# A change to a kernel

A Trainium2 kernel in raw Bass. Each change is traced through the code before it is run; then its result is given, and at the end why.

## The inputs

From the reference program:

~~~python
kernel_name = 'mk_seq_postln_d1_jaxref_r8_9f8425'
~~~

The reference program's inputs, by name, type and shape:

~~~text
L0_attn_hidden_states: float32 [8, 512, 128]
L0_attn_Wq: float32 [128, 512]
L0_attn_Wk: float32 [128, 64]
L0_attn_Wv: float32 [128, 64]
L0_attn_Wo: float32 [256, 128]
L0_ffn_wqkv: float32 [2, 128, 1536]
L0_ffn_q_scale: float32 [2, 64]
L0_ffn_k_scale: float32 [2, 64]
L0_ffn_wo: float32 [2, 512, 128]
L0_ffn_ln_g: float32 [2, 128]
L0_ffn_ln_b: float32 [2, 128]
L0_ffn_w1: float32 [2, 128, 682]
L0_ffn_b1: float32 [2, 682]
L0_ffn_w2: float32 [2, 341, 128]
L0_ffn_b2: float32 [2, 128]
~~~

## The kernel

This version passes the check below. Parts that the changes do not touch are left out, as marked.

~~~python
from contextlib import ExitStack
import concourse.bass as bass
from concourse import mybir
ALU = mybir.AluOpType
ACT = mybir.ActivationFunctionType
F32 = mybir.dt.float32
F32R = mybir.dt.float32r
BF16 = mybir.dt.bfloat16
I32 = mybir.dt.int32
AX_X = mybir.AxisListType.X
P = 128
B, S, C = 8, 512, 128
TT = S // P
LN_EPS = 1e-5
H, KV, D = 8, 2, 32
G = H // KV
NQK = (H + KV) * D
NQKV = NQK + KV * D
RD = D // 4
SPLIT = 3 * D
SM_SCALE = float(D) ** -0.5
LAYERS, LH, LD, W = 2, 8, 64, 64
INNER = LH * LD
PAIRS = LH // 2
KW = W + P
# ... lines 26 to 28 left out
HT = (HID + P - 1) // P
# ... lines 30 to 33 left out
    def __init__(self, sem, per, lead=1, unit=1):
        self.sem, self.per, self.lead, self.unit = sem, per, lead, unit
    def at(self, n, k):
        return n * (self.per * self.unit) + (self.lead * self.per + k) * self.unit
    def past(self, n, k, back=1):
        return n * (self.per * self.unit) + ((self.lead - back) * self.per + k) * self.unit
class Chain:
    def __init__(self, engine, sig, n, passed=None):
        self.engine, self.sig, self.n, self.count, self.passed = engine, sig, n, 0, passed
    def add(self, instruction):
# ... lines 44 to 50 left out
    def __call__(self, instruction):
        self.add(instruction)
        self.settle()
def rsqrt_step(dve, chain, k, out, x, tmp, least):
# ... lines 55 to 58 left out
    elif k == 1:
        step = dve.tensor_scalar(y.bitcast(I32), half.bitcast(I32), 1, None, ALU.logical_shift_right)
    elif k == 2:
        step = dve.tensor_scalar(z.bitcast(I32), y.bitcast(I32), -1.0, 1597463007.0, ALU.mult, ALU.add)
    elif k == 3:
        step = dve.tensor_scalar(half, half, -0.5, None, ALU.mult)
    elif (k - 4) % 3 == 0:
        step = dve.tensor_tensor(y, z, z, ALU.mult)
    elif (k - 4) % 3 == 1:
        step = dve.tensor_tensor(y, y, half, ALU.mult)
    else:
        step = dve.scalar_tensor_tensor(out=out if k == RSQRT_LINKS - 1 else z, in0=y, scalar=1.5, in1=z,
                                        op0=ALU.add, op1=ALU.mult)
    chain.add(step)
RSQRT_LINKS = 4 + 3 * 3
def layernorm_parts(dve, link, src, out, stats, mv, rstd, tmp):
    def statistics():
        for t in range(TT):
            link.add(dve.bn_stats(stats[:, t, :], src[:, t, :]))
        link.settle_apart()
        for t in range(TT):
            link.add(dve.bn_aggr(mv[:, t, :], stats[:, t, :]))
    def deviation(first=0, end=RSQRT_LINKS):
        if first == 0:
            link.settle()
            link.add(dve.tensor_scalar(rstd[:, 0, :], mv[:, :, 1], LN_EPS, None, ALU.add))
# ... lines 85 to 88 left out
    def result():
        for t in range(TT):
            link.add(dve.tensor_scalar(out[:, t, :], src[:, t, :], mv[:, t, 0:1], rstd[:, 1, t:t + 1],
                                       ALU.subtract, ALU.mult))
# ... lines 93 to 95 left out
    for part in layernorm_parts(*args):
        part()
LAYERNORM_LINKS = 3 * TT + 1 + RSQRT_LINKS
def global_attention_block(nc, io, xtok, xs, ident):
    with ExitStack() as ctx:
        def sb(name, shape, dt=F32):
            return ctx.enter_context(nc.sbuf_tensor(name, shape, dt))
        signals = []
        def signal(name, per, lead=1, unit=1):
            s = Signal(ctx.enter_context(nc.semaphore(name)), per, lead, unit)
            signals.append(s)
            return s
# ... lines 108 to 113 stand in the diff
        HEAD += [("gate", 1)] + [("turn", h) for h in range(3, H)]
        NP = len(HEAD)
        PIECE = {piece: k for k, piece in enumerate(HEAD)}
        FIRST_TURN = PIECE["turn", H]
        SLOTS = {
            0: [(0, ("turn", 6)), None, (0, ("turn", 7))],
            1: [(1, ("xT", 0)), (1, ("qkv", 0)), (1, ("qkv", 1))],
            2: [(1, ("qkv", 2)), (1, ("qkv", 3)), (1, ("gate", 0))],
            3: [None, None, None],
            4: [None, (1, ("turn", H)), (1, ("turn", H + 1))],
            5: [(1, ("turn", 0)), (1, ("turn", 1)), (1, ("turn", 2))],
            6: [(1, ("gate", 1)), (1, ("turn", 3)), None],
            7: [(1, ("turn", 4)), (1, ("turn", 5)), None],
# ... lines 127 to 131 left out
        wgate = sb("a_wgate", [P, H * D])
        wo = sb("a_wo", [P, KV, C])
# ... lines 134 to 139 left out
        q3 = sb("a_q3", [P, TT, NH, SPLIT])
        qT = sb("a_qT", [P, H, S], F32R)
        kT = [sb(f"a_kT{p}", [P, KV, S], F32R) for p in range(2)]
        v = sb("a_v", [P, KV, TT, D])
        nmax = sb("a_nmax", [P, H, TT])
        probs = sb("a_probs", [P, KV, G, TT, S])
        gate = [sb(f"a_gate{p}", [P, KV, S]) for p in range(2)]
# ... lines 147 to 150 left out
        og = sb("a_og", [P, KV, S])
# ... lines 152 to 162 left out
        head_read = signal("head_read", NP)
        gate_ready = signal("gate_ready", KV)
        split_link = signal("split_link", 7)
        dup_ready = signal("dup_ready", 2)
        s_done = signal("s_done", 2 * H)
        max_ready = signal("max_ready", 2 * H)
        mrow_done = signal("mrow_done", H)
        mrow_ready = signal("mrow_ready", H)
        st_done = signal("st_done", H * TT)
        exp_ready = signal("exp_ready", H * TT)
        pv_done = signal("pv_done", KV * TT)
        outs_ready = signal("outs_ready", 2 * KV)
        rden_link = signal("rden_link", 3 * KV, lead=2)
        v_ready = signal("v_ready", KV, lead=2)
        og_ready = signal("og_ready", KV)
# ... lines 178 to 189 left out
        def before(n, p, j, cur, prev):
            return (n, p, j - 1, cur) if j else (n - 1, 1 - p, H - 1, prev)
        def slot_piece(n, p, j, slot, cur, nxt):
            if SLOTS[j][slot] is None:
                return None
            ahead, piece = SLOTS[j][slot]
            if not (nxt if ahead else cur):
                return None
            return n + ahead, (p + ahead) % 2, piece
        def first_pieces():
            return [x for x in HEAD if x not in (("turn", 6), ("turn", 7))]
        block = ctx.enter_context(nc.Block())
        @block.sync
        def _(sp):
# ... lines 204 to 207 left out
            sp.dma_start(ident[:], io["ident"]).then_inc(consts_in, 16)
            sp.dma_start(wqkv[:, 0:H * D], io["wq"][:, 0:H * D]).then_inc(consts_in, 16)
            sp.dma_start(wqkv[:, H * D:NQK], io["wk"]).then_inc(consts_in, 16)
            sp.dma_start(wqkv[:, NQK:NQKV], io["wv"]).then_inc(consts_in, 16)
            sp.dma_start(wgate[:], io["wq"][:, H * D:2 * H * D]).then_inc(consts_in, 16)
# ... lines 213 to 221 left out
        def _(pool):
            pool.memset(ones32[:], 1.0).then_inc(consts_set, 1)
            for p in range(2):
                pool.wait_ge(consts_set, p + 1)
                pool.memset(kT[p][SPLIT:SPLIT + 1, :, :].bitcast(F32), 1.0).then_inc(consts_set, 1)
            pool.wait_ge(consts_set, SETS - 1)
            pool.memset(xs[:], 0.0).then_inc(consts_set, 1)
            def duplicate(n):
                pool.wait_ge(split_link.sem, split_link.at(n, 5))
                pool.sem_inc(passed, 1)
                pool.tensor_copy(q3[:, :, 0:H, D:2 * D], q3[:, :, 0:H, 0:D]).then_inc(dup_ready.sem, 1)
                pool.tensor_copy(q3[:, :, H:NH, 2 * D:], q3[:, :, H:NH, 0:D]).then_inc(dup_ready.sem, 1)
            def gated(n, g):
                pool.wait_ge(rden_link.sem, rden_link.at(n, 3 * g + 3))
                pool.wait_ge(wo_done.sem, wo_done.past(n, 1))
                pool.tensor_tensor(og[:, g, :], outs[:], rden[:], ALU.mult).then_inc(og_ready.sem, 1)
            def keep_v(n, p, g):
                pool.wait_ge(pv_done.sem, pv_done.past(n, (g + 1) * TT))
                pool.wait_ge(head_read.sem, head_read.at(n, PIECE["qkv", TT - 1] + 1))
# ... lines 241 to 243 left out
                if prev:
                    gated(n - 1, 0)
                if cur:
                    keep_v(n, p, 0)
                if nxt:
                    duplicate(n + 1)
                if prev:
                    gated(n - 1, 1)
                if cur:
                    keep_v(n, p, 1)
            over_batches(pool, lambda n, p: duplicate(n), batch, batch)
        @block.tensor
# ... lines 256 to 276 stand in the diff
                else:
                    if k == FIRST_TURN:
# ... lines 279 to 285 stand in the diff
                    pe.wait_ge(head_read.sem, head_read.at(n, PIECE["turn", 5] + 1))
                    pe.wait_ge(max_ready.sem, max_ready.past(n, 2 * H))
                else:
                    pe.wait_ge(max_ready.sem, max_ready.at(n, 2 * h + half))
                if h >= 6 and half == 0:
                    pe.wait_ge(head_read.sem, head_read.at(n, PIECE["turn", h] + 1))
                for t in range(2):
                    q = (2 * half + t) * P
                    last = pe.matmul(ps[:, S_BANK + t, :], qT[0:SPLIT, h, q:q + P], kT[p][0:SPLIT, h // G, :],
                                     start=True, stop=True)
                last.then_inc(s_done.sem, 1)
            def max_row(n, h):
# ... lines 298 to 303 left out
                for t in range(TT):
                    last = pe.transpose(ps[0:1, TAIL_BANK, t * P:(t + 1) * P], nmax[:, h, t:t + 1], ident[:])
                last.then_inc(mrow_done.sem, 1)
            def scores_t(n, p, h, tiles):
                if tiles[0] == 0:
                    pe.wait_ge(mrow_ready.sem, mrow_ready.at(n, h + 1))
                for t in tiles:
                    i = h * TT + t
                    pe.wait_ge(exp_ready.sem, exp_ready.at(n, i - NST + 1))
                    pe.matmul(ps[:, ST_BANK + i % NST, :], kT[p][0:SPLIT + 1, h // G, t * P:(t + 1) * P],
                              qT[0:SPLIT + 1, h, :], start=True, stop=True).then_inc(st_done.sem, 1)
            def weighted(n, p, g, t):
# ... lines 316 to 322 left out
                for j in range(G):
                    last = pe.matmul(ps[D * j:D * (j + 1), DEN_BANK, :], ones32[:],
                                     probs[:, g, j, t, :], start=(t == 0), stop=(t == TT - 1))
                last.then_inc(pv_done.sem, 1)
            def out_project(n):
                pe.wait_ge(og_ready.sem, og_ready.at(n, KV))
                pe.wait_ge(mrow_ready.sem, mrow_ready.at(n + 1, 5) if n_has_next(n) else mrow_ready.at(n, H))
                for t in range(TT):
                    for g in range(KV):
                        last = pe.matmul(ps[:, TAIL_BANK, t * C:(t + 1) * C], og[:, g, t * P:(t + 1) * P], wo[:, g, :],
                                         start=(g == 0), stop=(g == KV - 1))
                last.then_inc(wo_done.sem, 1)
            def n_has_next(n):
                return not (isinstance(n, int) and n == B - 1)
            def turn_result(n):
                pe.wait_ge(norm_link.sem, norm_link.at(n, norm_link.per - 1))
                pe.wait_ge(mrow_ready.sem, mrow_ready.at(n + 1, 7) if n_has_next(n) else mrow_ready.at(n, H))
                for t in range(TT):
                    last = pe.transpose(ps[:, TAIL_BANK, t * P:(t + 1) * P], y[:, t, :], ident[:])
                last.then_inc(xn_turned.sem, 1)
            def batch(n, p, cur, nxt, prev):
                for j in range(H):
                    bn, bp, bh, has_before = before(n, p, j, cur, prev)
                    def slot(i):
                        if x := slot_piece(n, p, j, i, cur, nxt):
                            piece(*x)
# ... lines 349 to 357 left out
                                weighted(n - back, (p + back) % 2, g, t)
                    if has_before:
                        scores_t(bn, bp, bh, [0, 1])
                    if cur:
                        scores(n, p, j, 1)
                    slot(1)
                    if has_before:
                        scores_t(bn, bp, bh, [2, 3])
                    slot(2)
                    if j == 5 and prev:
                        out_project(n - 1)
                    if j == 7 and prev:
# ... lines 370 to 384 stand in the diff
                    act.wait_ge(v_ready.sem, v_ready.past(n, KV, 2))
                    out = act.copy(qkv[p][:, i, :], bank[:, 0:NQKV])
                elif kind == "gate":
# ... lines 388 to 397 stand in the diff
                    i = h * TT + t
                    act.wait_ge(st_done.sem, st_done.at(n, i + 1))
                    if h % G == 0 and t == 0:
                        act.wait_ge(pv_done.sem, pv_done.past(n, (h // G + 1) * TT))
                    act.activation(probs[:, h // G, h % G, t, :], ps[:, ST_BANK + i % NST, :], ACT.Exp,
                                   scale=SM_SCALE).then_inc(exp_ready.sem, 1)
            def batch(n, p, cur, nxt, prev):
                for j in range(H):
                    bn, bp, bh, has_before = before(n, p, j, cur, prev)
                    def slot(i):
                        if x := slot_piece(n, p, j, i, cur, nxt):
                            read_piece(*x)
                    if has_before:
                        act.wait_ge(mrow_done.sem, mrow_done.at(bn, bh + 1))
                        act.copy(qT[SPLIT:SPLIT + 1, bh, :], ps[0:1, TAIL_BANK, :]).then_inc(mrow_ready.sem, 1)
# ... lines 413 to 416 left out
                    if j in OUT_COPY and prev:
                        g = OUT_COPY[j]
                        act.wait_ge(pv_done.sem, pv_done.at(n - 1, (g + 1) * TT))
                        act.wait_ge(og_ready.sem, og_ready.at(n - 1, g))
                        act.copy(dens[:], ps[:, DEN_BANK, :]).then_inc(outs_ready.sem, 1)
                    if has_before:
                        exponentials(bn, bh, [2, 3])
                    if j in OUT_COPY and prev:
                        act.copy(outs[:], ps[:, O_BANK, :]).then_inc(outs_ready.sem, 1)
                    slot(2)
                    if j == 7 and prev:
                        act.wait_ge(xn_turned.sem, xn_turned.at(n - 1, 1))
                        act.copy(xs[0:64, n - 1, 0:S], ps[0:64, TAIL_BANK, :]).then_inc(xs_ready.sem, 1)
# ... lines 430 to 436 stand in the diff
        def _(dve):
            dve.wait_ge(consts_in, CONSTS)
            dve.wait_ge(xtok_in, 16)
            dve.wait_ge(consts_set, SETS)
            def maxima(n, h, half):
                dve.wait_ge(s_done.sem, s_done.at(n, 2 * h + half + 1))
                if half == 0:
                    dve.wait_ge(mrow_done.sem, mrow_done.past(n, h + 1))
                dve.tensor_reduce(nmax[:, h, 2 * half:2 * half + 2], ps[:, S_BANK:S_BANK + 2, :], AX_X,
                                  ALU.max, negate=True).then_inc(max_ready.sem, 1)
            def rotate(n, p, split):
                dve.wait_ge(head_read.sem, head_read.at(n, PIECE["qkv", TT - 1] + 1))
# ... lines 449 to 452 left out
                split.add(dve.tensor_tensor(rot[:, 0], heads[:, :, :, 0:RD], cos, ALU.mult))
                split.add(dve.tensor_tensor(rot[:, 1, :, :, 0:hr], heads[:, :, :, hr:RD], sin[:, :, :, 0:hr], ALU.mult))
                split(dve.tensor_tensor(rot[:, 1, :, :, hr:RD], heads[:, :, :, 0:hr], sin[:, :, :, hr:RD], ALU.mult))
                split.add(dve.tensor_tensor(heads[:, :, :, 0:RD], rot[:, 0], rot[:, 1], ALU.add))
            def high_parts(n, p, split):
                dve.wait_ge(head_done.sem, head_done.past(n, NP))
                split.settle()
                split.add(dve.tensor_copy(q3[:, :, :, 0:D].bitcast(F32R),
                                          qkv[p][:, :, 0:NQK].rearrange("p t (h d) -> p t h d", d=D)))
            def low_parts(n, p, split):
                heads = qkv[p][:, :, 0:NQK].rearrange("p t (h d) -> p t h d", d=D)
                split.settle()
                split.add(dve.tensor_tensor(q3[:, :, H:NH, D:2 * D].bitcast(F32R), heads[:, :, H:NH, :],
# ... lines 466 to 476 stand in the diff
                    dve.wait_ge(outs_ready.sem, outs_ready.at(n, 2 * g + 2))
                    dve.wait_ge(og_ready.sem, og_ready.at(n, g))
                chain.add(dve.reciprocal(rden[:, cols], dens[:, cols]))
            def gates(n, p, chain, g):
                chain.settle()
                chain.add(dve.scalar_tensor_tensor(out=rden[:], in0=rden[:], scalar=0.5, in1=gate[p][:, g, :],
                                                   op0=ALU.mult, op1=ALU.mult))
            def residual(n, norm):
                dve.wait_ge(wo_done.sem, wo_done.at(n, 1))
                dve.wait_ge(xn_turned.sem, xn_turned.past(n, 1))
                dve.wait_ge(norm_link.sem, norm_link.past(n, norm_link.per))
                norm(dve.tensor_tensor(y[:], ps[:, TAIL_BANK, :].rearrange("p (t c) -> p t c", c=C),
                                       xtok[:, bass.ds(n * TT, TT), :], ALU.add))
            def batch(n, p, cur, nxt, prev):
# ... lines 491 to 494 left out
                for j in range(H):
                    for half in range(2):
# ... lines 497 to 503 left out
                        if nxt:
                            if (j, half) == (2, 1):
                                rotate(n + 1, 1 - p, split)
                            if (j, half) == (3, 0):
                                silu(n + 1, 1 - p, 0)
# ... lines 509 to 511 left out
                            if (j, half) == (6, 0):
                                silu(n + 1, 1 - p, 1)
                        if prev:
                            if (j, half) == (5, 1):
                                residual(n - 1, norm)
                                statistics()
                            if (j, half) == (6, 0):
                                deviation(0, 6)
                            if (j, half) == (6, 1):
                                deviation(6)
                            if (j, half) == (7, 0):
                                result()
                                norm.add(dve.tensor_copy(xtok[:, bass.ds((n - 1) * TT, TT), :], y[:]))
            def head(n, p):
                split = Chain(dve, split_link, n, passed)
                rotate(n, p, split)
# ... lines 528 to 534 stand in the diff
        def sb(name, shape, dt=F32):
            return ctx.enter_context(nc.sbuf_tensor(name, shape, dt))
        signals = []
        def signal(name, per, lead=1, unit=1):
            s = Signal(ctx.enter_context(nc.semaphore(name)), per, lead, unit)
            signals.append(s)
# ... lines 541 to 546 stand in the diff
        NP = len(HEAD)
        PIECE = {piece: k for k, piece in enumerate(HEAD)}
        FIRST_TURN = PIECE["turn", 1, 0]
        LATE = [("turn", 1, PAIRS - 1), ("turn", 0, PAIRS - 1)]
        SLOTS = {0: [(0, x) for x in LATE]}
        for step, pieces in ((1, [0, 1]), (2, [2]), (3, [3, 4]), (4, [5]), (5, [6, 7]), (6, [8]), (7, [9]), (8, [10]), (9, [11])):
            SLOTS[step] = [(1, HEAD[i]) for i in pieces]
        SLOTS |= {13 + a: [(1, ("turn", 1, a)), (1, ("turn", 0, a))] for a in range(PAIRS - 1)}
        OUT_STEP = 4
        T_LAG, O_LAG = 3, 4
        COS_STEP, NORM_STEP, ROT_STEP, NORMS = 3, 6, 4, 4
        ROTATED = [3 * (k + 1) for k in range(TT)] + [3 * TT + 4 * (k + 1) for k in range(TT)]
        wqkv = sb("b_wqkv", [P, 3 * INNER])
        wo = sb("b_wo", [P, PAIRS, C])
# ... lines 561 to 570 left out
        qk = sb("b_qk", [P, TT, 2, INNER])
# ... lines 572 to 578 left out
        qT = sb("b_qT", [P, PAIRS, S])
        kT = sb("b_kT", [P, PAIRS, W + S])
# ... lines 581 to 587 left out
        oT = sb("b_oT", [P, PAIRS, S])
# ... lines 589 to 607 left out
        proj_read = signal("b_proj_read", 3 * TT)
# ... lines 609 to 613 left out
        kT_ready = signal("b_kT_ready", PAIRS)
        qT_ready = signal("b_qT_ready", PAIRS)
        s_done = signal("b_s_done", NU)
        max_ready = signal("b_max_ready", NU)
# ... lines 618 to 624 left out
        oT_ready = signal("b_oT_ready", PAIRS)
# ... lines 626 to 653 left out
        def slot_pieces(n, p, u, cur, nxt):
            return [(n + ahead, (p + ahead) % 2, piece) for ahead, piece in SLOTS.get(u, [])
                    if (nxt if ahead else cur)]
        early = [x for x in HEAD if x not in LATE]
# ... lines 658 to 691 left out
        def _(pool):
            for p in range(2):
                pool.memset(v[p][:, 0, :], 0.0).then_inc(consts_set, 1)
            pool.memset(kT[:, :, 0:W], 0.0).then_inc(consts_set, 1)
# ... lines 696 to 698 left out
            pool.tensor_copy(identb[:], ident[:]).then_inc(consts_cast, 1)
# ... lines 700 to 704 left out
            def cosines(n, k):
                j, t = k // TT, k % TT
                pool.wait_ge(proj_read.sem, proj_read.at(n, PIECE["proj", t, j] + 1))
                x, r = (a[:, t, j, :].rearrange("p (h d) -> p h d", d=LD) for a in (qk, rot))
                pool.wait_ge(rot_link.sem, rot_link.past(n, ROTATED[k]))
                pool.tensor_tensor(r, x, tab[:, t, j, 0:1, :].to_broadcast([P, LH, LD]),
                                   ALU.mult).then_inc(cos_ready.sem, 1)
            def normalise(n, u):
                pool.wait_ge(rden_ready.sem, rden_ready.at(n, u + 1))
                pool.sem_inc(passed, 1)
                for r in range(2):
                    p_u = probs[:, u % NPB, r, W:W + KW]
                    pool.tensor_scalar(p_u, p_u, rden[:, u, r:r + 1], None, ALU.mult).then_inc(norm_ready.sem, 1)
# ... lines 718 to 737 left out
            with pool.Fori(0, LAYERS) as l:
# ... lines 739 to 741 left out
                for j in range(2):
                    s = qs[:, j:j + 1, :].to_broadcast([P, TT, LD])
                    pool.tensor_tensor(tab[:, :, j, 0, :], xpos[:, :, j, 0, :], s, ALU.mult).then_inc(tab_ready.sem, 1)
                    pool.tensor_tensor(tab[:, :, j, 1, 0:hd], xpos[:, :, j, 1, 0:hd], s[:, :, hd:LD], ALU.mult).then_inc(tab_ready.sem, 1)
                    pool.tensor_tensor(tab[:, :, j, 1, hd:LD], xpos[:, :, j, 1, hd:LD], s[:, :, 0:hd], ALU.mult).then_inc(tab_ready.sem, 1)
# ... lines 747 to 759 left out
                    pool.tensor_copy(hc[p][0:64, :], xs[0:64, n, 0:S]).then_inc(f_copied.sem, 1)
                    pool.tensor_copy(hc[p][64:P, :], xs[64:P, n, 1:S + 1]).then_inc(f_copied.sem, 1)
        SETS = 4
        @block.tensor
        def _(pe):
            pe.wait_ge(consts_cast, 2)
            pe.wait_ge(consts_set, SETS)
            def head_bank_free(n, k):
                kind, i, j = HEAD[k - 1]
                if kind == "proj":
                    pe.wait_ge(proj_read.sem, proj_read.at(n, k))
                elif i:
# ... lines 772 to 784 stand in the diff
                    if name in FIRST_AFTER_OUT:
                        pe.wait_ge(x_added.sem, x_added.past(n, 2, 2))
                    last = pe.matmul(bank, hT[:, i * P:(i + 1) * P], wqkv[:, j * INNER:(j + 1) * INNER],
                                     start=True, stop=True)
                else:
                    if k == FIRST_TURN:
                        pe.wait_ge(rot_link.sem, rot_link.at(n, rot_link.per))
                    for t in range(TT):
                        last = pe.transpose(bank[:, t * P:(t + 1) * P], qk[:, t, i, j * P:(j + 1) * P], ident[:])
                last.then_inc(head_done.sem, 1)
            def scores(n, p, u):
                a, t = u // TT, u % TT
                if t == 0:
                    pe.wait_ge(kT_ready.sem, kT_ready.at(n, a + 1))
                    pe.wait_ge(qT_ready.sem, qT_ready.at(n, a + 1))
# ... lines 800 to 803 left out
                for r in range(2):
                    rows = slice(LD * r, LD * r + LD)
                    pe.matmul(ps[:, 2 * (u % 2) + r, 0:KW], qT[rows, a, t * P:(t + 1) * P], kT[rows, a, t * P:t * P + KW],
                              start=True, stop=False)
                for r in range(2):
                    last = pe.matmul(ps[:, 2 * (u % 2) + r, 0:KW], identb[:], maskb[:, 0 if t == 0 else 1, :],
                                     start=False, stop=True)
                last.then_inc(s_done.sem, 1)
            def turn_probs(n, u):
# ... lines 813 to 817 left out
                for r in range(2):
                    for m in range(2):
                        last = pe.transpose(ps[:, PT_BANK + u % 2, (2 * r + m) * P:(2 * r + m + 1) * P],
                                            probs[:, u % NPB, r, m * P:(m + 1) * P], ident[:])
                last.then_inc(p_turned.sem, 1)
            def weighted(n, p, u):
# ... lines 824 to 831 left out
                for r in range(2):
                    h = 2 * a + r
                    last = pe.matmul(ps[LD * r:LD * r + LD, O_BANK, t * P:(t + 1) * P], v[p][W:P, t, h * LD:(h + 1) * LD],
                                     pT[W:P, u % 2, r, 0, :], start=False, stop=True)
                last.then_inc(pv_done.sem, 1)
            def out_project(n, after):
                pe.wait_ge(oT_ready.sem, oT_ready.at(n, PAIRS))
                if after is not None:
                    head_bank_free(n + 2, after)
                else:
                    pe.wait_ge(qT_ready.sem, qT_ready.at(n, PAIRS))
                for a in range(PAIRS):
                    last = pe.matmul(ps[:, HEAD_BANK, :], wo[:, a, :], oT[:, a, :], start=(a == 0), stop=(a == PAIRS - 1))
                last.then_inc(wo_done.sem, 1)
            FIRST_AFTER_OUT = [SLOTS[OUT_STEP + 1][0][1]]
            def batch(n, b, p, cur, nxt, prev):
                for u in range(NU):
                    pieces = slot_pieces(n, p, u, cur, nxt)
                    if cur:
                        scores(n, p, u)
                    for x in pieces[:1]:
                        piece(*x)
                    ln, lp, lu, there = lagged(n, p, u, T_LAG, cur, prev)
                    if there:
                        turn_probs(ln, lu)
                    for x in pieces[1:]:
                        piece(*x)
                    ln, lp, lu, there = lagged(n, p, u, O_LAG, cur, prev)
                    if there:
                        weighted(ln, lp, lu)
                    if u == OUT_STEP and prev:
# ... lines 863 to 869 stand in the diff
                        turn_probs(n - 1, u - T_LAG + NU)
                    if u < O_LAG:
                        weighted(n - 1, 1 - p, u - O_LAG + NU)
                out_project(n - 1, None)
            def turn_h(n):
                pe.wait_ge(hc_ready.sem, hc_ready.at(n, 1))
                pe.wait_ge(hg_ready.sem, hg_ready.past(n, 1))
                for t in range(TT):
                    last = pe.transpose(ps[:, 0, t * P:(t + 1) * P], hc[0][:, t * P:(t + 1) * P], ident[:])
                last.then_inc(hc_turned.sem, 1)
            def turn_hn(n):
                pe.wait_ge(ln_link.sem, ln_link.at(n, ln_link.per))
                for t in range(TT):
                    last = pe.transpose(ps[:, 0, t * P:(t + 1) * P], hn[0][:, t, :], ident[:])
                last.then_inc(hn_turned.sem, 1)
            def up(n):
                pe.wait_ge(hg_ready.sem, hg_ready.at(n, 1))
                for i in range(HT):
                    m = HSIZE[i]
                    for a in (1, 0):
                        bank = 1 + 2 * i + a
                        pe.wait_ge(mid_ready.sem, mid_ready.past(n, i + 1))
                        pe.matmul(ps[0:m, bank, :], w1[:, a * HID + i * P:a * HID + i * P + m], hg[:],
                                  start=True, stop=True).then_inc(up_done.sem, 1)
            def down(n):
                for i in range(HT):
# ... lines 896 to 899 left out
                    last = pe.matmul(ps[:, 7, :], w2[0:m, i, :], mid[0:m, i, :], start=(i == 0), stop=(i == HT - 1))
                last.then_inc(down_done.sem, 1)
# ... lines 902 to 911 left out
            with pe.Fori(0, LAYERS) as l:
# ... lines 913 to 922 left out
                pe.wait_ge(oT_ready.sem, oT_ready.at(l * B + B - 1, PAIRS))
                pe.sem_inc(passed, 1)
                over_ffn(pe, l, ffn_first, ffn)
            pe.wait_ge(mid_ready.sem, mid_ready.at(LAYERS * B - 1, HT))
            pe.wait_ge(hg_ready.sem, hg_ready.at(LAYERS * B - 1, 1))
            pe.sem_inc(passed, 1)
            with pe.Fori(0, B // 2) as m:
                for p in range(2):
                    n = m * 2 + p
                    pe.wait_ge(f_copied.sem, f_copied.at(n, 2))
                    pe.wait_ge(f_link.sem, f_link.past(n, 1, 2))
                    for t in range(TT):
                        last = pe.transpose(ps[:, p, t * P:(t + 1) * P], hc[p][:, t * P:(t + 1) * P], ident[:])
                    last.then_inc(f_turned.sem, 1)
# ... lines 937 to 960 stand in the diff
                if u >= NPB:
                    act.wait_ge(p_turned.sem, p_turned.at(n, u - NPB + 1))
                else:
                    act.wait_ge(p_turned.sem, p_turned.past(n, u - NPB + 1 + NU))
                for r in range(2):
                    h = 2 * a + r
                    act.activation(probs[:, u % NPB, r, W:W + KW], ps[:, 2 * (u % 2) + r, 0:KW],
                                   ACT.Exp, scale=rn[p][:, t, 0, h:h + 1], bias=bias[:, u, r:r + 1],
                                   accum_out=den[:, u, r:r + 1]).then_inc(exp_ready.sem, 1)
            def copy_pT(n, u):
                act.wait_ge(p_turned.sem, p_turned.at(n, u + 1))
# ... lines 972 to 975 left out
                act.copy(pT[:, u % 2].rearrange("p r m q -> p (r m q)"), ps[:, PT_BANK + u % 2, :]).then_inc(pT_ready.sem, 1)
            def copy_oT(n, a):
                act.wait_ge(pv_done.sem, pv_done.at(n, (a + 1) * TT))
                act.wait_ge(wo_done.sem, wo_done.past(n, 1))
                act.copy(oT[:, a, :], ps[:, O_BANK, :]).then_inc(oT_ready.sem, 1)
# ... lines 981 to 985 left out
                if there and lu % TT == TT - 1:
                    copy_oT(ln, lu // TT)
            def batch(n, b, p, cur, nxt, prev):
                for u in range(NU):
                    pieces = slot_pieces(n, p, u, cur, nxt)
                    for x in pieces[:1]:
                        read_piece(*x)
                    if cur:
                        exponentials(n, p, u)
                    for x in pieces[1:]:
                        read_piece(*x)
# ... lines 997 to 1003 stand in the diff
                        copy_pT(n - 1, u - T_LAG + NU)
                copy_oT(n - 1, PAIRS - 1)
            def scale_h(n):
                act.wait_ge(hn_turned.sem, hn_turned.at(n, 1))
                act.wait_ge(up_done.sem, up_done.past(n, 2 * HT))
                act.activation(hg[:], ps[:, 0, :], ACT.Identity, scale=cols[:, LNG:LNG + 1],
                               bias=cols[:, LNB:LNB + 1]).then_inc(hg_ready.sem, 1)
            def ffn(n, b, nxt):
                for i in range(HT):
                    m = HSIZE[i]
                    act.wait_ge(up_done.sem, up_done.at(n, 2 * i + 1))
# ... lines 1015 to 1024 left out
        def _(dve):
# ... lines 1026 to 1028 left out
            def squares(n, k):
                t, j = k // 2, k % 2
                dve.wait_ge(sq_ready.sem, sq_ready.at(n, k + 1))
                dve.tensor_reduce(ss[:, t, j, :], sq[:, j, :].rearrange("p (h d) -> p h d", d=LD), AX_X,
                                  ALU.add).then_inc(ss_ready.sem, 1)
            def norms(n, p, link, k):
# ... lines 1035 to 1039 left out
                elif k == RSQRT_LINKS:
                    link.settle()
                    link.add(dve.tensor_scalar(rn[p][:, :, 0, :], rn[p][:, :, 0, :], QK_SCALE, None, ALU.mult))
            def rotate(n, link, k, between):
                j, t = k // TT, k % TT
                x, r, a = (z.rearrange("p (h d) -> p h d", d=LD) for z in (qk[:, t, j, :], rot[:, t, j, :], part[:]))
# ... lines 1046 to 1048 left out
                dve.wait_ge(proj_read.sem, proj_read.at(n, PIECE["proj", t, j] + 1))
                link.add(dve.tensor_tensor(a[:, :, 0:hd], x[:, :, hd:LD], sin[:, :, 0:hd], ALU.mult))
                link.add(dve.tensor_tensor(a[:, :, hd:LD], x[:, :, 0:hd], sin[:, :, hd:LD], ALU.mult))
# ... lines 1052 to 1054 left out
                link.add(dve.tensor_tensor(x, r, a, ALU.add))
            def scale_keys(n, p, link, k):
                t = k - TT
                x = qk[:, t, 1, :].rearrange("p (h d) -> p h d", d=LD)
                nrm = rn[p][:, t, 1, :].rearrange("p (h o) -> p h o", o=1).to_broadcast([P, LH, LD])
                dve.wait_ge(rn_link.sem, rn_link.at(n, RSQRT_LINKS))
                link.settle()
                link.add(dve.tensor_tensor(x, x, nrm, ALU.mult))
            def maxima(n, u):
                dve.wait_ge(s_done.sem, s_done.at(n, u + 1))
                b2 = 2 * (u % 2)
                dve.tensor_reduce(nmax[:, u, :], ps[:, b2:b2 + 2, 0:KW], AX_X, ALU.max, negate=True).then_inc(max_ready.sem, 1)
            def biases(n, p, u):
                a, t = u // TT, u % TT
                dve.wait_ge(max_ready.sem, max_ready.at(n, u + 1))
                dve.wait_ge(rn_link.sem, rn_link.at(n, rn_link.per))
                dve.tensor_tensor(bias[:, u, :], nmax[:, u, :], rn[p][:, t, 0, 2 * a:2 * a + 2], ALU.mult).then_inc(bias_ready.sem, 1)
            def denominators(n, u):
# ... lines 1073 to 1082 stand in the diff
                    x = xs[64 * r:64 * r + 64, b, r:r + S]
                    dve.tensor_tensor(x, ps[64 * r:64 * r + 64, HEAD_BANK, :], x, ALU.add).then_inc(x_added.sem, 1)
            def batch(n, b, p, cur, nxt, prev):
                rn_chain, rot_chain = linker(rn_link, n + 1), linker(rot_link, n + 1)
                for u in range(NU):
                    def norm_step(i):
                        k = (u - NORM_STEP) * NORMS + i
                        if nxt and 0 <= k <= RSQRT_LINKS:
                            norms(n + 1, 1 - p, rn_chain, k)
                    if cur:
                        maxima(n, u)
                    norm_step(0)
# ... lines 1095 to 1103 left out
                    for xn, xp, (kind, i, j) in slot_pieces(n, p, u, cur, nxt):
                        if kind == "proj" and j < 2:
                            squares(xn, 2 * i + j)
                        if kind == "turn" and not i:
                            copy_qT(xn, j)
# ... lines 1109 to 1112 left out
                    else:
                        norm_step(2)
                    norm_step(3)
            def head(n, b, p):
                for k in range(2 * TT):
                    squares(n, k)
                chain = linker(rn_link, n)
                for k in range(RSQRT_LINKS + 1):
                    norms(n, p, chain, k)
                chain = linker(rot_link, n)
                for k in range(2 * TT):
                    rotate(n, chain, k, lambda: None)
# ... lines 1125 to 1131 stand in the diff
            def layernorm(n):
                dve.wait_ge(hc_turned.sem, hc_turned.at(n, 1))
                dve.wait_ge(hn_turned.sem, hn_turned.past(n, 1))
                layernorm_steps(dve, linker(ln_link, n), ps[:, 0, :].rearrange("p (t c) -> p t c", c=C), hn[0], stats,
                                mv, rstd, lnsmall)
            def ffn(n, b, nxt):
                if nxt:
                    layernorm(n + 1)
                for i in range(HT):
                    m = HSIZE[i]
                    dve.wait_ge(gelu_ready.sem, gelu_ready.at(n, i + 1))
                    dve.wait_ge(up_done.sem, up_done.at(n, 2 * i + 2))
                    dve.wait_ge(down_done.sem, down_done.past(n, 1))
                    dve.scalar_tensor_tensor(out=mid[0:m, i, :], in0=ps[0:m, 1 + 2 * i, :], scalar=cols[0:m, B1A + i:B1A + i + 1],
                                             in1=gelu[0:m, i, :], op0=ALU.add, op1=ALU.mult).then_inc(mid_ready.sem, 1)
                dve.wait_ge(down_done.sem, down_done.at(n, 1))
                dve.wait_ge(hc_ready.sem, hc_ready.at(n, 1))
                for r in range(2):
                    rows = slice(64 * r, 64 * r + 64)
                    x = xs[rows, b, r:r + S]
                    dve.scalar_tensor_tensor(out=x, in0=ps[rows, 7, :], scalar=cols[rows, B2:B2 + 1], in1=x,
                                             op0=ALU.add, op1=ALU.add).then_inc(x_out.sem, 1)
# ... lines 1154 to 1160 left out
            with dve.Fori(0, B // 2) as m:
                for p in range(2):
# ... lines 1163 to 1166 left out
                    link(dve.tensor_tensor(hn[p][:], ps[:, p, :].rearrange("p (t c) -> p t c", c=C),
                                           xtok[:, bass.ds(n * TT, TT), :], ALU.add))
                    layernorm_steps(dve, link, hn[p], hn[p], stats, mv, rstd, lnsmall)
def build(nc, io):
    with ExitStack() as ctx:
        ident = ctx.enter_context(nc.sbuf_tensor("ident_sb", [P, P], F32))
        xtok = ctx.enter_context(nc.sbuf_tensor("xtok", [P, B * TT, C], F32))
        xs = ctx.enter_context(nc.sbuf_tensor("xs", [P, B, XW], F32))
        global_attention_block(nc, io, xtok, xs, ident)
        ffn_block(nc, io, xtok, xs, ident)
def shape_constants():
# ... lines 1178 to 1188 left out
    power = (t - f(S // 2)) / f(W // 2)
# ... lines 1190 to 1195 left out
    i, j = np.arange(P)[:, None], np.arange(KW)[None, :] - W
    seen = (j <= i) & (j >= i - W)
    mask = np.stack([np.where(seen & (j >= 0), 0, MASKED), np.where(seen, 0, MASKED)], 1).astype(f)
    return {"rope": rope, "xpos": xpos, "mask": mask, "ident": np.eye(P, dtype=f)}
# ... lines 1200 to 1214 left out
    for at, name in ((LNG, "L0_ffn_ln_g"), (LNB, "L0_ffn_ln_b"), (B2, "L0_ffn_b2")):
# ... lines 1216 to 1225 left out
~~~

## The check

Each version is built for the chip and then run in the instruction-level simulator with its race detector on. The run must end, and the outputs must be finite and agree with the reference within bounds. A version can fail by a data race, a semaphore race, a deadlock, NaN or inf, wrong values, a read of memory that it has not written, or a refusal by the build. The simulator fills memory that was never written with NaN and refuses most reads of bytes that still belong to an earlier tile. The race detector takes semaphore waits and drains, with what follows from them, as order. Queue order serves between TensorE's matmuls and transposes, except in the row-tile case below; on another engine it does not order a compute instruction's write after an earlier compute instruction's read, whatever the distance. It also counts as data races, when nothing orders them, two engines on one PSUM bank and 32-partition quadrant, reads included; two matmuls from different row tiles of one tiling mode into one bank and quadrant; and two Pool instructions in which different Q7 cores both read or both write the same 16 partitions, the cores being counted from each operand's start partition. A wait on an engine's compute instruction covers its earlier compute instructions. Most reads of SBUF or PSUM bytes last written under another tensor's name are refused, padding included.

## Change 1, to the kernel above

~~~diff
--- before.py
+++ after.py
@@ -108,6 +108,7 @@
         ps = ctx.enter_context(nc.psum_tensor("ps_a", [P, 8, 512], F32))
         S_BANK, ST_BANK, HEAD_BANK, O_BANK, DEN_BANK, TAIL_BANK = 0, 2, 4, 5, 6, 7
         NST = 2
+        FIRST_BANKS = [HEAD_BANK, 0, 1, 2, 3]
         NH = H + KV
         HEAD = [("xT", 0)] + [("qkv", t) for t in range(TT)] + [("gate", 0)]
         HEAD += [("turn", H + g) for g in range(KV)] + [("turn", h) for h in range(3)]
@@ -256,21 +257,24 @@
         def _(pe):
             pe.wait_ge(consts_in, CONSTS)
             pe.wait_ge(consts_set, SETS)
-            def piece(n, p, name):
+            def piece(n, p, name, banks=(HEAD_BANK,)):
                 kind, i = name
                 k = PIECE[name]
-                bank = ps[:, HEAD_BANK, :]
-                if k:
-                    pe.wait_ge(head_read.sem, head_read.at(n, k))
-                    if HEAD[k - 1][0] == "gate":
-                        pe.wait_ge(gate_ready.sem, gate_ready.at(n, HEAD[k - 1][1] + 1))
-                else:
+                bank = ps[:, banks[k % len(banks)], :]
+                last_one = k - len(banks)
+                if last_one >= 0:
+                    pe.wait_ge(head_read.sem, head_read.at(n, last_one + 1))
+                    if HEAD[last_one][0] == "gate":
+                        pe.wait_ge(gate_ready.sem, gate_ready.at(n, HEAD[last_one][1] + 1))
+                elif k == 0:
                     pe.wait_ge(head_read.sem, head_read.past(n, NP))
                 if kind == "xT":
                     pe.wait_ge(x_loaded.sem, x_loaded.at(n, 1))
                     for t in range(TT):
                         last = pe.transpose(bank[:, t * P:(t + 1) * P], xstage[:, t, :], ident[:])
                 elif kind == "qkv":
+                    if i == 0:
+                        pe.wait_ge(head_read.sem, head_read.at(n, 1))
                     last = pe.matmul(bank[:, 0:NQKV], xT[p][:, i * P:(i + 1) * P], wqkv[:], start=True, stop=True)
                 elif kind == "gate":
                     last = pe.matmul(bank, wgate[:, i * P:(i + 1) * P], xT[p][:], start=True, stop=True)
@@ -279,7 +283,7 @@
                         pe.wait_ge(split_link.sem, split_link.at(n, split_link.per))
                         pe.wait_ge(dup_ready.sem, dup_ready.at(n, 2))
                     for t in range(TT):
-                        last = pe.transpose(ps[0:SPLIT, HEAD_BANK, t * P:(t + 1) * P], q3[:, t, i, :], ident[:])
+                        last = pe.transpose(bank[0:SPLIT, t * P:(t + 1) * P], q3[:, t, i, :], ident[:])
                 last.then_inc(head_done.sem, 1)
             def scores(n, p, h, half):
                 if h == 0 and half == 0:
@@ -370,15 +374,17 @@
                         turn_result(n - 1)
             def head(n, p):
                 for name in first_pieces():
-                    piece(n, p, name)
+                    piece(n, p, name, FIRST_BANKS)
+                pe.wait_ge(head_read.sem, head_read.at(n, len(first_pieces())))
+                pe.wait_ge(gate_ready.sem, gate_ready.at(n, KV))
             over_batches(pe, head, batch, batch)
         @block.scalar
         def _(act):
-            def read_piece(n, p, name):
+            def read_piece(n, p, name, banks=(HEAD_BANK,)):
                 kind, i = name
                 k = PIECE[name]
                 act.wait_ge(head_done.sem, head_done.at(n, k + 1))
-                bank = ps[:, HEAD_BANK, :]
+                bank = ps[:, banks[k % len(banks)], :]
                 if kind == "xT":
                     out = act.copy(xT[p][:], bank)
                 elif kind == "qkv":
@@ -388,10 +394,10 @@
                     act.wait_ge(gate_ready.sem, gate_ready.at(n, i))
                     out = act.activation(tanh[:], bank, ACT.Tanh, scale=0.5)
                 elif i >= H:
-                    out = act.copy(kT[p][0:SPLIT, i - H, :], ps[0:SPLIT, HEAD_BANK, :])
+                    out = act.copy(kT[p][0:SPLIT, i - H, :], bank[0:SPLIT, :])
                 else:
                     act.wait_ge(st_done.sem, st_done.past(n, (i + 1) * TT))
-                    out = act.copy(qT[0:SPLIT, i, :], ps[0:SPLIT, HEAD_BANK, :])
+                    out = act.copy(qT[0:SPLIT, i, :], bank[0:SPLIT, :])
                 out.then_inc(head_read.sem, 1)
             def exponentials(n, h, tiles):
                 for t in tiles:
@@ -430,7 +436,7 @@
                         act.copy(xs[64:P, n - 1, 1:S + 1], ps[64:P, TAIL_BANK, :]).then_inc(xs_ready.sem, 1)
             def head(n, p):
                 for name in first_pieces():
-                    read_piece(n, p, name)
+                    read_piece(n, p, name, FIRST_BANKS)
             act.wait_ge(consts_set, SETS)
             over_batches(act, head, batch, batch)
         @block.vector
@@ -466,11 +472,11 @@
                                             q3[:, :, H:NH, 0:D], ALU.subtract))
                 split.add(dve.tensor_tensor(q3[:, :, 0:H, 2 * D:].bitcast(F32R), heads[:, :, 0:H, :],
                                             q3[:, :, 0:H, 0:D], ALU.subtract))
-            def silu(n, p, g):
+            def silu(n, p, g, banks=(HEAD_BANK,)):
                 dve.wait_ge(head_read.sem, head_read.at(n, PIECE["gate", g] + 1))
                 dve.wait_ge(rden_link.sem, rden_link.past(n, 3 * g + 3, 2))
                 dve.scalar_tensor_tensor(out=gate[p][:, g, :], in0=tanh[:], scalar=1.0,
-                                         in1=ps[:, HEAD_BANK, :], op0=ALU.add, op1=ALU.mult).then_inc(gate_ready.sem, 1)
+                                         in1=ps[:, banks[PIECE["gate", g] % len(banks)], :], op0=ALU.add, op1=ALU.mult).then_inc(gate_ready.sem, 1)
             def reciprocals(n, chain, g, half):
                 cols = slice(half * S // 2, (half + 1) * S // 2)
                 if half == 0:
@@ -528,7 +534,7 @@
                 high_parts(n, p, split)
                 low_parts(n, p, split)
                 for g in range(KV):
-                    silu(n, p, g)
+                    silu(n, p, g, FIRST_BANKS)
             over_batches(dve, head, batch, batch)
 def ffn_block(nc, io, xtok, xs, ident):
     with ExitStack() as ctx:
@@ -541,6 +547,7 @@
             return s
         ps = ctx.enter_context(nc.psum_tensor("ps_b", [P, 8, 512], F32))
         PT_BANK, O_BANK, HEAD_BANK = 4, 6, 7
+        FIRST_BANKS = [HEAD_BANK, 0, 1, 2, 3]
         NU = PAIRS * TT
         HEAD = [("proj", t, j) for t in range(TT) for j in range(2)] + [("proj", t, 2) for t in range(TT)]
         HEAD += [("turn", j, a) for a in range(PAIRS) for j in (1, 0)]
@@ -772,13 +779,13 @@
                     pe.wait_ge(kT_ready.sem, kT_ready.at(n, j + 1))
                 else:
                     pe.wait_ge(qT_ready.sem, qT_ready.at(n, j + 1))
-            def piece(n, p, name):
+            def piece(n, p, name, banks=(HEAD_BANK,)):
                 kind, i, j = name
                 k = PIECE[name]
-                bank = ps[:, HEAD_BANK, :]
-                if k:
-                    head_bank_free(n, k)
-                else:
+                bank = ps[:, banks[k % len(banks)], :]
+                if k >= len(banks):
+                    head_bank_free(n, k + 1 - len(banks))
+                if k == 0:
                     pe.wait_ge(h_ready.sem, h_ready.at(n, 1))
                     pe.wait_ge(qT_ready.sem, qT_ready.past(n, PAIRS))
                 if kind == "proj":
@@ -863,7 +870,9 @@
                         out_project(n - 1, PIECE[SLOTS[OUT_STEP][-1][1]] + 1 if nxt else None)
             def head(n, b, p):
                 for x in early:
-                    piece(n, p, x)
+                    piece(n, p, x, FIRST_BANKS)
+                pe.wait_ge(kT_ready.sem, kT_ready.at(n, PAIRS - 1))
+                pe.wait_ge(qT_ready.sem, qT_ready.at(n, PAIRS - 1))
             def drain(n, b, p, cur, nxt, prev):
                 for u in range(OUT_STEP + 1):
                     if u < T_LAG:
@@ -937,24 +946,25 @@
         @block.scalar
         def _(act):
             act.wait_ge(consts_set, SETS)
-            def read_piece(n, p, name):
+            def read_piece(n, p, name, banks=(HEAD_BANK,)):
                 kind, i, j = name
+                bank = ps[:, banks[PIECE[name] % len(banks)], :]
                 if kind == "turn":
                     if i:
                         act.wait_ge(head_done.sem, head_done.at(n, PIECE[name] + 1))
                         act.wait_ge(s_done.sem, s_done.past(n, (j + 1) * TT))
-                        act.copy(kT[:, j, W:], ps[:, HEAD_BANK, :]).then_inc(kT_ready.sem, 1)
+                        act.copy(kT[:, j, W:], bank).then_inc(kT_ready.sem, 1)
                     return
                 act.wait_ge(head_done.sem, head_done.at(n, PIECE[name] + 1))
                 if j < 2:
                     k = 2 * i + j
                     act.wait_ge(ss_ready.sem, ss_ready.at(n, k - 1))
-                    act.copy(qk[:, i, j, :], ps[:, HEAD_BANK, :]).then_inc(proj_read.sem, 1)
+                    act.copy(qk[:, i, j, :], bank).then_inc(proj_read.sem, 1)
                     act.wait_ge(proj_read.sem, proj_read.at(n, k + 1))
                     act.activation(sq[:, j, :], qk[:, i, j, :], ACT.Square).then_inc(sq_ready.sem, 1)
                 else:
                     act.wait_ge(pv_done.sem, pv_done.past(n, NU, 2))
-                    act.copy(v[p][:, i + 1, :], ps[:, HEAD_BANK, :]).then_inc(proj_read.sem, 1)
+                    act.copy(v[p][:, i + 1, :], bank).then_inc(proj_read.sem, 1)
             def exponentials(n, p, u):
                 a, t = u // TT, u % TT
                 act.wait_ge(bias_ready.sem, bias_ready.at(n, u + 1))
@@ -997,7 +1007,7 @@
                     step_tail(n, p, u, cur, prev)
             def head(n, b, p):
                 for x in early:
-                    read_piece(n, p, x)
+                    read_piece(n, p, x, FIRST_BANKS)
             def drain(n, b, p, cur, nxt, prev):
                 for u in range(O_LAG):
                     if u < T_LAG:
@@ -1073,10 +1083,10 @@
                 dve.wait_ge(exp_ready.sem, exp_ready.at(n, 2 * u + 2))
                 dve.wait_ge(norm_ready.sem, norm_ready.past(n, 2 * u + 2))
                 dve.reciprocal(rden[:, u, :], den[:, u, :]).then_inc(rden_ready.sem, 1)
-            def copy_qT(n, a):
+            def copy_qT(n, a, banks=(HEAD_BANK,)):
                 dve.wait_ge(head_done.sem, head_done.at(n, PIECE["turn", 0, a] + 1))
                 dve.wait_ge(s_done.sem, s_done.past(n, (a + 1) * TT))
-                dve.tensor_copy(qT[:, a, :], ps[:, HEAD_BANK, :]).then_inc(qT_ready.sem, 1)
+                dve.tensor_copy(qT[:, a, :], ps[:, banks[PIECE["turn", 0, a] % len(banks)], :]).then_inc(qT_ready.sem, 1)
             def add_x(n, b):
                 dve.wait_ge(wo_done.sem, wo_done.at(n, 1))
                 for r in range(2):
@@ -1125,7 +1135,7 @@
                     if k >= TT:
                         scale_keys(n, p, chain, k)
                 for a in range(PAIRS - 1):
-                    copy_qT(n, a)
+                    copy_qT(n, a, FIRST_BANKS)
             def drain(n, b, p, cur, nxt, prev):
                 denominators(n - 1, NU - 1)
                 add_x(n - 1, b - 1)
~~~

### Trace

1. The hunks in order.
   - `global_attention_block`: `FIRST_BANKS = [4, 0, 1, 2, 3]` over `ps_a`.
   - PE `piece`: bank becomes `banks[k % len(banks)]`; the reuse wait moves from piece k-1 to piece k-len; a `head_read` wait is added for `qkv` 0.
   - Turn transposes go to `bank[0:SPLIT, ...]`.
   - PE `head`: passes `FIRST_BANKS` and ends with two waits, on `head_read` and `gate_ready`.
   - ACT `read_piece` and `head`: same bank choice.
   - DVE `silu` and its `head`: same bank choice.
   - `ffn_block`: `FIRST_BANKS = [7, 0, 1, 2, 3]` over `ps_b`; PE `piece`, ACT `read_piece` and DVE `copy_qT` follow; PE `head` ends with waits on `kT_ready` and `qT_ready`.

2. Piece numbers, first block. `HEAD` is xT 0, qkv 1 to 4, gate0 5, turn8 6, turn9 7, turn0 to turn2 8 to 10, gate1 11, turn3 to turn7 12 to 16, so NP is 17. `first_pieces()` drops turn6 and turn7, leaving k = 0 to 14 without a hole. Banks: k0 4, k1 0, k2 1, k3 2, k4 3, k5 4, k6 0, k7 1, k8 2, k9 3, k10 4, k11 0, k12 1, k13 2, k14 3. PE, ACT and DVE all use the same formula on `PIECE`, so writer and reader agree: gate1 is 11 % 5 = 1, which is bank 0 on all three.

3. Does the default tuple keep the old waits in the steady loop? With one bank, `last_one = k - 1`, so k >= 1 waits for `head_read.at(n, k)` and, behind a gate, `gate_ready`. k = 0 gives -1 and takes `elif k == 0`. Same as before; the extra wait for `qkv` 0 is `at(n, 1)`, already implied at k = 1.

4. Is xT in SBUF before k1 to k5 read it? Piece 1 now skips the bank wait, since `last_one` is -4. The added `if i == 0: pe.wait_ge(head_read.sem, head_read.at(n, 1))` stands there, and `head_read` 1 is raised by `act.copy(xT[p][:], bank)`. Pieces 2 to 5 follow this wait on the PE queue. Closed by that line.

5. Bank reuse, first block.
   - k5 on bank 4 waits for `head_read` 1, the xT copy.
   - k6 on bank 0 waits for `head_read` 2, the qkv0 copy; being `FIRST_TURN` it also waits for all 7 split links and 2 duplicates.
   - k10 on bank 4 has `last_one` 5, a gate: it waits for `head_read` 6 and `gate_ready` 1, so both the ACT tanh and the DVE `silu` reads have ended.
   - k11 on bank 0 waits for `head_read` 7; k14 on bank 3 waits for 10.

   ACT and DVE both read a gate bank, but `silu` waits for `head_read` of that gate, so those reads are ordered.

6. Who guards gate1 in bank 0? No later early piece uses bank 0, while `scores` writes `S_BANK` 0. Could `scores` overtake the DVE read? The head's last line is `pe.wait_ge(gate_ready.sem, gate_ready.at(n, KV))`, which needs `silu` 1. The line before it waits for `head_read` 15, covering turn3 to turn5 in banks 1 to 3. `S_BANK` and `ST_BANK` are therefore clear for the first batch. Turn6 (k = 15) then waits for `head_read` 15, and bank 4 last held turn2, read by then.

7. Could the head hang? DVE `rotate` needs `head_read` 5, given by pieces 0 to 4. The split chain ends before `silu` 0, and gate0 (k5) needs only `head_read` 1. ACT reads gate0 with `gate_ready.at(n, 0)`, reads turn8 to turn2 next, and at gate1 waits for `gate_ready` 1, which `silu` 0 gives. PE at k10 waits for that value too, and `silu` 0 needs only gate0's tanh. No cycle.

8. Two ACT copies may now be in flight in sequence without a PE wait between them. They write different SBUF slices (`qkv[p][:, i, :]`, `kT`, `qT[0:SPLIT, i, :]`). `tanh` is shared, and is guarded by `gate_ready.at(n, i)`. `head_read` is raised by ACT for each piece, and a wait on an engine's compute instruction covers its earlier compute instructions, so each count has one meaning.

9. Piece numbers, second block: proj j < 2 are 0 to 7, proj j = 2 are 8 to 11, turns are 12 to 19. `early` is 0 to 17. Banks repeat 7, 0, 1, 2, 3; k15 is 7, k16 is 0, k17 is 1. `head_bank_free(n, k + 1 - 5)` looks at `HEAD[k - 5]`.
   - k5 waits for `proj_read` 1; k16 looks at HEAD[11] and waits for `proj_read` 12.
   - k17 looks at HEAD[12], turn (1, 0), and waits for `kT_ready` 1.

   Each matches the bank's previous occupant. `copy_qT` with a = 2 is k17, 17 % 5 = 2, bank 1, agreeing with PE.

10. End of that head: `kT_ready` 3 and `qT_ready` 3 cover turns 12 to 17, and proj reads were covered by k13 to k16. `scores` on banks 0 to 3 therefore starts on read banks. LATE k18 uses the default bank 7 and waits for `qT_ready` 3; bank 7's last occupant, k15, needs 2. Closed.

11. This head runs for each layer, so are banks 0 to 3 free after the first layer's FFN? Bank 0 is read by ACT `scale_h`, and `up` waits for `hg_ready.at(n, 1)`; the layernorm's DVE read precedes `hn_turned`. Banks 1 to 3 hold `up` outputs, bank 2 read by gelu and banks 1 and 3 by the DVE write of `mid`, which waits for `gelu_ready`. `down` consumes `mid` on PE; its waits lie in lines 896 to 899, left out. Since `mid` is its moving operand, the passing kernel needs that order there, for the last batch too. PE comes to the next head after `down`, so the four banks have been read. Bank 7 still carries piece 0, as before.

12. Progress there: `squares` frees `sq` through `ss_ready`, `rotate` needs `proj_read` up to 8, and PE's `FIRST_TURN` wait comes at k12, after pieces 0 to 11 whose waits are ACT reads only. DVE comes to `copy_qT` after rotating; k17 waits for `kT_ready` 1, given by ACT at k12. No cycle.

13. Legality: every matmul stays within one 512-column fp32 bank, as the Trainium skill's PSUM page demands, and only ACT and DVE read PSUM. Proj pieces write whole banks and turns four 128-column blocks; qkv reads only `0:NQKV`, as written. Turn transposes and projections use all 128 rows, so no row tiles mix. No allocation grows.

14. Weighing: the riskiest new accesses are gate1's bank 0 against the first `scores`, closed by `gate_ready.at(n, KV)`, and the second layer's head on banks 0 to 3, closed by PE's order behind `down`. No fault was found; the forecast is a pass.

Verdict before the run: it passes the check (chance of passing: 90 in 100).

### Result

The version passed the check.

## Why change 1 passed

A near version failed with a data race:

~~~text
PsumBankConflict: PSUM bank conflict (core 0): PE WRITE(ps_a) and the earlier DVE READ(ps_a) both use PSUM bank 0, partitions 0-31, and nothing orders them: the earlier instruction is DVE instruction #9 and engine PE is only synchronized with DVE instructions through #8.
[cut]
~~~

From that version to this one:

~~~diff
--- before.py
+++ after.py
@@ -377,4 +377,5 @@
                     piece(n, p, name, FIRST_BANKS)
                 pe.wait_ge(head_read.sem, head_read.at(n, len(first_pieces())))
+                pe.wait_ge(gate_ready.sem, gate_ready.at(n, KV))
             over_batches(pe, head, batch, batch)
         @block.scalar
~~~

The place most easily broken is gate 1 in the first attention block. Its `PIECE` number is 11, and 11 % 5 = 1, so `FIRST_BANKS` puts it in bank 0. The last early piece is 14, so no later early piece reuses bank 0 or waits for its reader. Two engines read that bank: ACT for the tanh, then DVE in `silu` through `in1=ps[:, banks[...], :]`. The next PE write there is the first `scores`, since `S_BANK` is 0. `head_read` at `len(first_pieces())` = 15 covers only the ACT reads. The DVE read is covered by `pe.wait_ge(gate_ready.sem, gate_ready.at(n, KV))`, which needs `silu` 1.

The near version lacks only that line, and it failed with a PE write against an earlier DVE read of `ps_a` bank 0. PE was synchronized through DVE #8 but not #9. The seven `split_link` instructions followed by the two `silu` calls make nine, so #8 is likely `silu` 0, which piece 10 already awaits through `gate_ready` 1, and #9 likely `silu` 1. The PE write is likely the first `scores`.

The deciding rule, that two engines on one PSUM bank and quadrant must be ordered, reads included, comes from the check and the message. The Trainium skill's PSUM page states the same for the chip.

The trace in hindsight. The forecast was right, and by the real cause: step 6 found that nothing later among the early pieces guards bank 0, and named the `gate_ready.at(n, KV)` wait that the near run shows to be needed.

Step 12 is false in "pieces 0 to 11 whose waits are ACT reads only". Piece 0 waits for `h_ready` and for `qT_ready.past(n, PAIRS)`, and `qT_ready` is raised by DVE. Piece 6, the one in `FIRST_AFTER_OUT`, waits for `x_added`, also raised by DVE. The pass shows that these waits were met. Step 7's "`silu` 0 needs only gate0's tanh" also leaves out a printed wait, `rden_link.past(n, 3 * g + 3, 2)`; the pass shows that it was met too.

Step 11 rested on the left-out waits of `down`; the pass settles for the simulator that banks 0 to 3 are free at the second layer's head.

To carry over. When a prologue's pieces are spread over banks that the main loop also uses, check for each bank's last occupant that every engine reading it is awaited before the loop's first write; here a count of the ACT reads did not cover the DVE read.
